# PSUM copy-bank reuse guards on the tensor engine for a hand-synchronised cross-attention plus ternary FFN kernel

A Trainium2 kernel in raw Bass, reviewed for correctness before it was run.

## The reference

~~~python
import numpy as np
import jax
import jax.numpy as jnp
def _softmax(x, axis=-1):
    return jax.nn.softmax(x, axis=axis)
def _gelu(x):
    return jax.nn.gelu(x, approximate=True)
def _silu(x):
    return jax.nn.silu(x)
def _sigmoid(x):
    return jax.nn.sigmoid(x)
def _layernorm(x, axis=-1, eps=1e-05):
    m = jnp.mean(x, axis=axis, keepdims=True)
    v = jnp.var(x, axis=axis, keepdims=True)
    return (x - m) / jnp.sqrt(v + eps)
def _scatter_add(tgt, idx, src, axis=0):
    return tgt.at[idx].add(src)
def _segment_sum(src, seg, n):
    return jax.ops.segment_sum(src, seg, n)
kernel_name = 'mk_xattn_ffn_d1_seqx_r8_ecbbb5'
def setup_inputs(seed: int=0):
    np.random.seed(seed)
    _w = jnp.asarray
    def _rec_inputs():
        import jax
        import jax.numpy as jnp
        _rk = jax.random.key(seed)
        x = -0.000125 + 0.9999 * jax.random.normal(jax.random.fold_in(_rk, 1), (64, 128, 128), jnp.float32)
        _lenS = 128 - jax.random.randint(jax.random.fold_in(_rk, 7), (64,), 0, max(1, 128 // 4) + 1, jnp.int32)
        _lenS2 = 77 - jax.random.randint(jax.random.fold_in(_rk, 8), (64,), 0, max(1, 77 // 4) + 1, jnp.int32)
        _ctx_768P = jax.random.normal(jax.random.fold_in(_rk, 11), (64, 16, 96), jnp.float32)
        _ctx_768c = jax.random.dirichlet(jax.random.fold_in(_rk, 511), 0.3 * jnp.ones((16,), jnp.float32), (64, 77))
        _ctx_768t = jnp.einsum('bsk,bkd->bsd', _ctx_768c, _ctx_768P)
        _ctx_768t = _ctx_768t * jax.lax.rsqrt(jnp.mean(jnp.square(_ctx_768t)) + 1e-12) * 0.953939
        ctx_768 = 0.00272024 + 0.999456 * (_ctx_768t + 0.3 * jax.random.normal(jax.random.fold_in(_rk, 611), (64, 77, 96), jnp.float32))
        return (x, ctx_768)
    x, ctx_768 = _rec_inputs()
    def _L0_xattn_setup():
        import jax, jax.numpy as jnp
        import numpy as np
        HEADS = 16
        DIM_HEAD = 64
        SCALE = DIM_HEAD ** (-0.5)
        QUERY_DIM = 128
        CONTEXT_DIM = 96
        INNER_DIM = HEADS * DIM_HEAD
        key = jax.random.key(seed)
        ks = jax.random.split(key, 7)
        B, Nq, Nk = (8, 512, 77)
        x = jax.random.normal(ks[0], (B, Nq, QUERY_DIM), dtype=jnp.float32)
        context = jax.random.normal(ks[1], (B, Nk, CONTEXT_DIM), dtype=jnp.float32)
        Wq = jax.random.normal(ks[2], (QUERY_DIM, INNER_DIM), dtype=jnp.float32) * QUERY_DIM ** (-0.5)
        Wk = jax.random.normal(ks[3], (CONTEXT_DIM, INNER_DIM), dtype=jnp.float32) * CONTEXT_DIM ** (-0.5)
        Wv = jax.random.normal(ks[4], (CONTEXT_DIM, INNER_DIM), dtype=jnp.float32) * CONTEXT_DIM ** (-0.5)
        Wo = jax.random.normal(ks[5], (INNER_DIM, QUERY_DIM), dtype=jnp.float32) * INNER_DIM ** (-0.5)
        bo = jnp.zeros((QUERY_DIM,), dtype=jnp.float32)
        return {'x': x, 'context': context, 'Wq': Wq, 'Wk': Wk, 'Wv': Wv, 'Wo': Wo, 'bo': bo}
    _L0_xattn_all = _L0_xattn_setup()
    _L0_xattn_in = {k: v for k, v in _L0_xattn_all.items() if k in ('Wq', 'Wk', 'Wv', 'Wo', 'bo')}
    del _L0_xattn_all
    def _L0_ffn_setup():
        import jax, jax.numpy as jnp
        import numpy as np
        HIDDEN = 128
        INNER = 512
        def _weight_quant(w):
            scale = 1.0 / jnp.clip(jnp.mean(jnp.abs(w)), 1e-05)
            wq = jnp.clip(jnp.round(w * scale), -1.0, 1.0) / scale
            return w + jax.lax.stop_gradient(wq - w)
        def _act_quant(x):
            scale = 127.0 / jnp.clip(jnp.max(jnp.abs(x), axis=-1, keepdims=True), 1e-05)
            xq = jnp.clip(jnp.round(x * scale), -128.0, 127.0) / scale
            return x + jax.lax.stop_gradient(xq - x)
        def _bitlinear(x, w):
            return jnp.einsum('bsi,oi->bso', _act_quant(x), _weight_quant(w))
        key = jax.random.key(seed)
        k0, k1, k2, k3 = jax.random.split(key, 4)
        x = jax.random.normal(k0, (4, 256, HIDDEN), dtype=jnp.float32)
        w_gate = jax.random.normal(k1, (INNER, HIDDEN), dtype=jnp.float32) / np.sqrt(HIDDEN)
        w_up = jax.random.normal(k2, (INNER, HIDDEN), dtype=jnp.float32) / np.sqrt(HIDDEN)
        w_down = jax.random.normal(k3, (HIDDEN, INNER), dtype=jnp.float32) / np.sqrt(INNER)
        return {'x': x, 'w_gate': w_gate, 'w_up': w_up, 'w_down': w_down}
    _L0_ffn_all = _L0_ffn_setup()
    _L0_ffn_in = {k: v for k, v in _L0_ffn_all.items() if k in ('w_gate', 'w_up', 'w_down')}
    del _L0_ffn_all
    return {'x': x, 'ctx_768': ctx_768, 'L0_xattn_Wq': _L0_xattn_in['Wq'], 'L0_xattn_Wk': _L0_xattn_in['Wk'], 'L0_xattn_Wv': _L0_xattn_in['Wv'], 'L0_xattn_Wo': _L0_xattn_in['Wo'], 'L0_xattn_bo': _L0_xattn_in['bo'], 'L0_ffn_w_gate': _L0_ffn_in['w_gate'], 'L0_ffn_w_up': _L0_ffn_in['w_up'], 'L0_ffn_w_down': _L0_ffn_in['w_down']}
def reference(x, ctx_768, L0_xattn_Wq, L0_xattn_Wk, L0_xattn_Wv, L0_xattn_Wo, L0_xattn_bo, L0_ffn_w_gate, L0_ffn_w_up, L0_ffn_w_down):
    import jax
    import jax.numpy as jnp
    def _L0_xattn_ref(x, context, Wq, Wk, Wv, Wo, bo):
        import jax, jax.numpy as jnp
        import numpy as np
        HEADS = 16
        DIM_HEAD = 64
        SCALE = DIM_HEAD ** (-0.5)
        QUERY_DIM = 128
        CONTEXT_DIM = 96
        INNER_DIM = HEADS * DIM_HEAD
        B, Nq, _ = x.shape
        Nk = context.shape[1]
        q = x @ Wq
        k = context @ Wk
        v = context @ Wv
        q = q.reshape(B, Nq, HEADS, DIM_HEAD).transpose(0, 2, 1, 3)
        k = k.reshape(B, Nk, HEADS, DIM_HEAD).transpose(0, 2, 1, 3)
        v = v.reshape(B, Nk, HEADS, DIM_HEAD).transpose(0, 2, 1, 3)
        sim = jnp.einsum('bhid,bhjd->bhij', q, k) * SCALE
        attn = jax.nn.softmax(sim, axis=-1)
        out = jnp.einsum('bhij,bhjd->bhid', attn, v)
        out = out.transpose(0, 2, 1, 3).reshape(B, Nq, INNER_DIM)
        return out @ Wo + bo
    def _L0_ffn_ref(x, w_gate, w_up, w_down):
        import jax, jax.numpy as jnp
        import numpy as np
        HIDDEN = 128
        INNER = 512
        def _weight_quant(w):
            scale = 1.0 / jnp.clip(jnp.mean(jnp.abs(w)), 1e-05)
            wq = jnp.clip(jnp.round(w * scale), -1.0, 1.0) / scale
            return w + jax.lax.stop_gradient(wq - w)
        def _act_quant(x):
            scale = 127.0 / jnp.clip(jnp.max(jnp.abs(x), axis=-1, keepdims=True), 1e-05)
            xq = jnp.clip(jnp.round(x * scale), -128.0, 127.0) / scale
            return x + jax.lax.stop_gradient(xq - x)
        def _bitlinear(x, w):
            return jnp.einsum('bsi,oi->bso', _act_quant(x), _weight_quant(w))
        gate = jax.nn.silu(_bitlinear(x, w_gate))
        up = _bitlinear(x, w_up)
        return _bitlinear(gate * up, w_down)
    x = x + _L0_xattn_ref(_layernorm(x, axis=-1), ctx_768, L0_xattn_Wq, L0_xattn_Wk, L0_xattn_Wv, L0_xattn_Wo, L0_xattn_bo)
    x = x + _L0_ffn_ref(_layernorm(x, axis=-1), L0_ffn_w_gate, L0_ffn_w_up, L0_ffn_w_down)
    return x
_drawn_inputs = setup_inputs
def setup_inputs(seed=0):
    import zlib
    import numpy as np
    out = dict(_drawn_inputs(seed))
    spreads = {'L0_xattn_bo': (0.0, 0.1)}
    factors = {}
    for name, (base, spread) in spreads.items():
        noise = np.random.default_rng([zlib.crc32(name.encode()), seed]).standard_normal(out[name].shape)
        drawn = base * np.exp(spread * noise) if base else spread * noise
        out[name] = jnp.asarray(drawn.astype(out[name].dtype))
    for name, factor in factors.items():
        out[name] = (out[name] * factor).astype(out[name].dtype)
    return out
~~~

## The kernel before

This version failed with a data race:

~~~text
PsumBankConflict: PSUM bank conflict (core 0): PE WRITE(copy_ps0) and the earlier Activation READ(copy_ps0) both use PSUM bank 3, partitions 0-31, and nothing orders them: the earlier instruction is Activation instruction #28 and engine PE is only synchronized with Activation instructions through #27. Two engines may not access one 2048-byte PSUM bank within the same 32-partition quadrant at the same time, reads included and whether or not their bytes overlap (here partitions 0-77 on Activation and 0-77 on PE): the bank is one single-ported RAM per partition and the hardware does not arbitrate. On trn2 the NEFF runs to completion and NRT reports TRAINIUM_NC_ERROR_TYPE_PSUM_COLLISION (NRT_EXEC_COMPLETED_WITH_ERR, code 1004), a colliding read can return corrupted data and a colliding Activation or DVE write is mostly dropped; measured for every pairing of a PE write, an Activation read or write and a DVE read or write in one block, clean across quadrants and across banks. Order the two with a semaphore wait, or put them on different banks. (neuron-cc's scheduler fences such pairs, in a pass concourse does not run; Tile serializes the accesses to each PSUM bank.)
Prior Instruction I-755 : ACT Activation wait:S[v_ready]>=2 out=[dt.float32@val_set+512:[[2048, 78], [1, 512]]] in=[dt.float32@copy_ps0_set:[[512, 78], [1, 512]], 0, 1, 0] func=ActivationFunctionType.Copy  update:S[v_copied]++1
[cut]
~~~

~~~python
from contextlib import ExitStack
import concourse.bass as bass
from concourse import mybir
F32 = mybir.dt.float32
F32R = mybir.dt.float32r
BF16 = mybir.dt.bfloat16
ALU = mybir.AluOpType
ACT = mybir.ActivationFunctionType
AX = mybir.AxisListType
BATCHES, TOKENS, DIM = 64, 128, 128
KEYS, CTX_DIM = 77, 96
HEADS, HEAD_DIM = 16, 64
HIDDEN = 512
INNER = HEADS * HEAD_DIM
KP = KEYS + 1
KROWS = 128
GROUP = 4
GROUPS = BATCHES // GROUP
UNROLL = 2 * GROUP
LAG = 4
HC = 4
CHUNKS = HEADS // HC
EPS = 1e-5
QMAX = 127.0
TINY = 1e-5
ROUND = 1.5 * 2.0 ** 23
SCALE = HEAD_DIM ** -0.5
S_COLS = (6 * KP, 6 * KP, 4 * KP)
def later(i, n):
    return not isinstance(i, int) or i >= n
def runs(b):
    return not isinstance(b, int) or 0 <= b < BATCHES
def next_group(i):
    return not isinstance(i, int) or i < BATCHES - GROUP
def has_next(i):
    return not isinstance(i, int) or i < BATCHES - 1
def steps(eng, step):
    for i in range(UNROLL):
        step(i, i, i // GROUP, 0)
    with eng.Fori(1, BATCHES // UNROLL - 1) as turn:
        for j in range(UNROLL):
            step(turn * UNROLL + j, j, turn * 2 + j // GROUP, turn)
    for i in range(BATCHES - UNROLL, BATCHES + LAG):
        step(i, i % UNROLL, i // GROUP, i // UNROLL)
def build(nc, x_d, ctx_d, wq_d, wk_d, wv_d, wo_d, bo_d, wf_d, out_d):
    with ExitStack() as stack:
        def sb(name, shape, dt=F32):
            return stack.enter_context(nc.sbuf_tensor(name, shape, dt))
        def bank(name):
            return stack.enter_context(nc.psum_tensor(name, [128, 512], F32))
        def sem(name):
            return stack.enter_context(nc.semaphore(name))
        at_hi = sb("at_hi", [CTX_DIM, HEADS, DIM], F32R)
        at_lo = sb("at_lo", [CTX_DIM, HEADS, DIM], F32R)
        wv_hi = sb("wv_hi", [CTX_DIM, INNER], F32R)
        wv_lo = sb("wv_lo", [CTX_DIM, INNER], F32R)
        wo = sb("wo", [128, INNER // 128, DIM])
        bo = sb("bo", [128, DIM])
        tern = sb("tern", [128, 3, HIDDEN], BF16)
        ident = sb("ident", [128, 128])
        mean_ones = sb("mean_ones", [128, 128])
        minus_half = sb("minus_half", [128, GROUP])
        eps = sb("eps", [128, GROUP])
        wsum = sb("wsum", [128, 3])
        wmean = sb("wmean", [128, 3])
        wscale = sb("wscale", [128, 3])
        wdeq = sb("wdeq", [128, 3])
        x_in = sb("x_in", [128, 2, GROUP, DIM])
        xn = sb("xn", [128, 2, GROUP, DIM])
        xb = sb("xb", [128, 2, GROUP, DIM])
        ctx_in = sb("ctx_in", [CTX_DIM, 2, GROUP, KP])
        ctx_hi = sb("ctx_hi", [CTX_DIM, 2, GROUP, KP], F32R)
        ctx_lo = sb("ctx_lo", [CTX_DIM, 2, GROUP, KP], F32R)
        g_hi = sb("g_hi", [128, 2, GROUP, HEADS * KP], F32R)
        g_lo = sb("g_lo", [128, 2, GROUP, HEADS * KP], F32R)
        out_sb = sb("out_sb", [128, 2, GROUP, DIM])
        bst1 = sb("bst1", [128, 2, GROUP, 6])
        mv1 = sb("mv1", [128, 2, GROUP, 2])
        rstd1 = sb("rstd1", [128, 2, GROUP])
        xt_hi = sb("xt_hi", [128, 2, TOKENS], F32R)
        xt_lo = sb("xt_lo", [128, 2, TOKENS], F32R)
        rowmax = sb("rowmax", [128, 2, HEADS])
        prob = sb("prob", [128, 2, HEADS, KP])
        prob_t = sb("prob_t", [KROWS, HEADS, TOKENS])
        rowsum = sb("rowsum", [128, 2, HEADS])
        rowrcp = sb("rowrcp", [128, 2, HEADS])
        val = sb("val", [KROWS, 2, INNER])
        ot_sb = sb("ot_sb", [128, INNER])
        x1 = sb("x1", [128, GROUP, DIM])
        bst2 = sb("bst2", [128, 2, 6])
        mv2 = sb("mv2", [128, 2, 2])
        rstd2 = sb("rstd2", [128, 2])
        x2n = sb("x2n", [128, DIM])
        xmax = sb("xmax", [128, 2])
        xstep = sb("xstep", [128, 2])
        xscale = sb("xscale", [128, 2])
        x2r = sb("x2r", [128, DIM])
        x2t = sb("x2t", [128, TOKENS], BF16)
        fdeq = sb("fdeq", [128, 2, 2])
        hdeq = sb("hdeq", [128, 2])
        hbuf = sb("hbuf", [128, 4, HIDDEN])
        th, gs, hh, hr = (hbuf[:, n, :] for n in range(4))
        hmax = sb("hmax", [128, 2])
        hstep = sb("hstep", [128, 2])
        hscale = sb("hscale", [128, 2])
        ddeq = sb("ddeq", [128, 2])
        ht = sb("ht", [128, HIDDEN], BF16)
        wq_raw = prob_t[0:HEAD_DIM, :, :]
        wk_raw = val[0:HEAD_DIM, :, :].rearrange("p a n -> p (a n)")[:, 0:HEADS * CTX_DIM]\
            .rearrange("p (h d) -> p h d", h=HEADS)
        wv_raw = ot_sb[0:CTX_DIM, :]
        wf_raw = hbuf[:, 0:3, :]
        score_ps = stack.enter_context(nc.psum_tensor("score_ps", [128, 3, 512], F32))
        copy_ps = [bank("copy_ps0"), bank("copy_ps1")]
        vec_ps = [bank("vec_ps0"), bank("vec_ps1")]
        g_ps = bank("g_ps")
        COPY_USES = ["pt0", "pt1", "pt2", "pt3", "v0", "ot0", "v1", "ot1", "ht", "gate"]
        VEC_USES = ["y", "x2t", "xnt", "up", "down"]
        def copy_bank(use, j):
            return copy_ps[(COPY_USES.index(use) + j * len(COPY_USES)) % 2]
        def a_bank(c):
            return (copy_ps[0], copy_ps[1], vec_ps[0], g_ps)[c]
        def vec_bank(use, j):
            return vec_ps[(VEC_USES.index(use) + j * len(VEC_USES)) % 2]
        wq_loaded = sem("wq_loaded")
        wk_loaded = sem("wk_loaded")
        wv_loaded = sem("wv_loaded")
        wf_loaded = sem("wf_loaded")
        wo_loaded = sem("wo_loaded")
        bo_loaded = sem("bo_loaded")
        x_loaded = [sem("x_loaded0"), sem("x_loaded1")]
        ctx_loaded = [sem("ctx_loaded0"), sem("ctx_loaded1")]
        out_free = [sem("out_free0"), sem("out_free1")]
        consts = sem("consts")
        ident_ready = sem("ident_ready")
        padded = sem("padded")
        a_ready = sem("a_ready")
        at_hi_done = sem("at_hi_done")
        at_split = sem("at_split")
        wv_hi_done = sem("wv_hi_done")
        wv_split = sem("wv_split")
        wf_summed = sem("wf_summed")
        wmean_ready = sem("wmean_ready")
        wf_step = sem("wf_step")
        tern_ready = sem("tern_ready")
        s_ready = sem("s_ready")
        pt_ready = sem("pt_ready")
        v_ready = sem("v_ready")
        ot_ready = sem("ot_ready")
        ht_ready = sem("ht_ready")
        gate_ready = sem("gate_ready")
        up_ready = sem("up_ready")
        x2t_ready = sem("x2t_ready")
        xnt_ready = sem("xnt_ready")
        y_ready = sem("y_ready")
        down_ready = sem("down_ready")
        g_ready = sem("g_ready")
        pt_copied = sem("pt_copied")
        v_copied = sem("v_copied")
        ot_copied = sem("ot_copied")
        ht_copied = sem("ht_copied")
        gate_tanh_done = sem("gate_tanh_done")
        h_rounded = sem("h_rounded")
        g_hi_done = sem("g_hi_done")
        exp_done = sem("exp_done")
        max_done = sem("max_done")
        s_shifted = sem("s_shifted")
        sum_done = sem("sum_done")
        rcp_done = sem("rcp_done")
        g_split = sem("g_split")
        gate_used = sem("gate_used")
        up_used = sem("up_used")
        hmax_done = sem("hmax_done")
        hstep_done = sem("hstep_done")
        hscale_done = sem("hscale_done")
        bst2_done = sem("bst2_done")
        mv2_done = sem("mv2_done")
        x2n_done = sem("x2n_done")
        xmax_done = sem("xmax_done")
        xstep_done = sem("xstep_done")
        xscale_done = sem("xscale_done")
        x2r_done = sem("x2r_done")
        x2t_copied = sem("x2t_copied")
        xt_hi_done = sem("xt_hi_done")
        xt_split = sem("xt_split")
        y_added = sem("y_added")
        down_added = sem("down_added")
        ctx_hi_done = sem("ctx_hi_done")
        ctx_split = sem("ctx_split")
        bst_seen = sem("bst_seen")
        bst1_done = sem("bst1_done")
        mv1_done = sem("mv1_done")
        p_ready = sem("p_ready")
        var1_done = sem("var1_done")
        rstd1_done = sem("rstd1_done")
        xc_done = sem("xc_done")
        xn_done = sem("xn_done")
        xb_done = sem("xb_done")
        var2_done = sem("var2_done")
        rstd2_done = sem("rstd2_done")
        fdeq_done = sem("fdeq_done")
        hdeq_done = sem("hdeq_done")
        ddeq_done = sem("ddeq_done")
        block = stack.enter_context(nc.Block())
        @block.sync
        def _(sp):
            def load_group(g, p):
                sp.dma_start(x_in[:, p, :, :], x_d[:, bass.ds(g * GROUP, GROUP), :]).then_inc(x_loaded[p], 16)
                sp.dma_start(ctx_in[:, p, :, :], ctx_d[:, bass.ds(g * GROUP, GROUP), :]).then_inc(ctx_loaded[p], 16)
            def load_over(g, p):
                sp.wait_ge(xb_done, g - 1)
                sp.wait_ge(ctx_split, g - 1)
                load_group(g, p)
            def store_group(g, p):
                sp.wait_ge(down_added, g * GROUP + GROUP)
                sp.dma_start(out_d[:, bass.ds(g * GROUP, GROUP), :], out_sb[:, p, :, :]).then_inc(out_free[p], 16)
            for p in range(2):
                sp.sem_inc(out_free[p], 16)
            sp.dma_start(wq_raw, wq_d).then_inc(wq_loaded, 16)
            sp.dma_start(wk_raw, wk_d).then_inc(wk_loaded, 16)
            load_group(0, 0)
            sp.dma_start(wv_raw, wv_d).then_inc(wv_loaded, 16)
            sp.dma_start(bo[:, :], bo_d.broadcast_to([128, DIM])).then_inc(bo_loaded, 16)
            sp.dma_start(wf_raw, wf_d).then_inc(wf_loaded, 16)
            sp.dma_start(wo[:, :, :], wo_d).then_inc(wo_loaded, 16)
            load_group(1, 1)
            load_over(2, 0)
            load_over(3, 1)
            with sp.Fori(2, GROUPS // 2) as pair:
                for p in range(2):
                    load_over(pair * 2 + p, p)
                    store_group(pair * 2 + (p - 4), p)
            for g in range(GROUPS - 4, GROUPS):
                store_group(g, g % 2)
            for p in range(2):
                sp.wait_ge(out_free[p], 16 + 16 * GROUPS // 2)
        @block.gpsimd
        def _(pool):
            pool.memset(ident[:, :], 0.0).then_inc(consts, 1)
            pool.memset(mean_ones[:, :], 1.0 / (DIM * HIDDEN)).then_inc(consts, 1)
            pool.memset(minus_half[:, :], -0.5).then_inc(consts, 1)
            pool.memset(eps[:, :], EPS).then_inc(consts, 1)
            pool.wait_ge(consts, 4)
            pool.affine_select(out=ident[:, :], in_=ident[:, :], compare_op=ALU.not_equal, fill=1.0,
                               base=0, pattern=[[-1, 128]], channel_multiplier=1).then_inc(ident_ready, 1)
            def norm_group(g, p):
                pool.wait_ge(mv1_done, g * GROUP + GROUP)
                pool.tensor_tensor(rstd1[:, p, :], mv1[:, p, :, 1], eps[:, :], ALU.add).then_inc(var1_done, 1)
                pool.wait_ge(var1_done, g + 1)
                pool.tensor_tensor(rstd1[:, p, :], rstd1[:, p, :], minus_half[:, :], ALU.pow)\
                    .then_inc(rstd1_done, 1)
                pool.wait_ge(rstd1_done, g + 1)
                whole = [128, GROUP, DIM]
                pool.tensor_tensor(xn[:, p, :, :], x_in[:, p, :, :], mv1[:, p, :, 0:1].broadcast_to(whole),
                                   ALU.subtract).then_inc(xc_done, 1)
                pool.wait_ge(xc_done, g + 1)
                pool.tensor_tensor(xn[:, p, :, :], xn[:, p, :, :], rstd1[:, p, :].unsqueeze(2).broadcast_to(whole),
                                   ALU.mult).then_inc(xn_done, 1)
            def add_bias(p):
                pool.tensor_tensor(xb[:, p, :, :], x_in[:, p, :, :],
                                   bo[:, :].unsqueeze(1).broadcast_to([128, GROUP, DIM]), ALU.add)\
                    .then_inc(xb_done, 1)
            norm_group(0, 0)
            pool.memset(prob[:, :, :, :], 0.0).then_inc(padded, 1)
            pool.wait_ge(a_ready, HEADS // HC)
            pool.memset(val[:, :, :], 0.0).then_inc(padded, 1)
            pool.memset(prob_t[:, :, :], 0.0).then_inc(padded, 1)
            pool.wait_ge(bo_loaded, 16)
            add_bias(0)
            def step(i, j, g, turn):
                k, p = j % GROUP, (j // GROUP) % 2
                b, q = i - 3, (j - 3) % 2
                if runs(b):
                    pool.wait_ge(mv2_done, b + 1)
                    pool.tensor_tensor(rstd2[:, q:q + 1], mv2[:, q, 1:2], eps[:, 0:1], ALU.add).then_inc(var2_done, 1)
                    pool.wait_ge(var2_done, b + 1)
                    pool.tensor_tensor(rstd2[:, q:q + 1], rstd2[:, q:q + 1], minus_half[:, 0:1], ALU.pow)\
                        .then_inc(rstd2_done, 1)
                if k == 0 and next_group(i):
                    norm_group(g + 1, 1 - p)
                if k == 2 and next_group(i):
                    if later(i, GROUP):
                        pool.wait_ge(y_added, i - 2)
                    add_bias(1 - p)
                if runs(b):
                    pool.wait_ge(xstep_done, b + 1)
                    if later(i, 5):
                        pool.wait_ge(up_used, b - 1)
                    pool.tensor_tensor(fdeq[:, q, :], wdeq[:, 0:2], xstep[:, q:q + 1].broadcast_to([128, 2]), ALU.mult)\
                        .then_inc(fdeq_done, 1)
                    pool.wait_ge(fdeq_done, b + 1)
                    pool.tensor_tensor(hdeq[:, q:q + 1], fdeq[:, q, 0:1], fdeq[:, q, 1:2], ALU.mult)\
                        .then_inc(hdeq_done, 1)
                b, q = i - 4, j % 2
                if runs(b):
                    pool.wait_ge(hstep_done, b + 1)
                    if later(i, 6):
                        pool.wait_ge(down_added, b - 1)
                    pool.tensor_tensor(ddeq[:, q:q + 1], wdeq[:, 2:3], hstep[:, q:q + 1], ALU.mult)\
                        .then_inc(ddeq_done, 1)
                if runs(i):
                    for n, (h0, h1) in enumerate(((0, 12), (12, HEADS))):
                        part = prob[:, j % 2, h0:h1, 0:KEYS]
                        pool.wait_ge(rcp_done, i * 2 + n + 1)
                        pool.tensor_tensor(part, part, rowrcp[:, j % 2, h0:h1].unsqueeze(2)
                                           .broadcast_to([128, h1 - h0, KEYS]), ALU.mult).then_inc(p_ready, 1)
            steps(pool, step)
        @block.scalar
        def _(act):
            for c in range(HEADS // HC):
                act.wait_ge(a_ready, c + 1)
                act.activation(at_hi[:, c * HC:(c + 1) * HC, :], a_bank(c)[0:CTX_DIM, :]
                               .rearrange("p (h d) -> p h d", h=HC), ACT.Copy, scale=SCALE).then_inc(at_hi_done, 1)
            act.wait_ge(wv_loaded, 16)
            act.activation(wv_hi[:, :], wv_raw, ACT.Copy).then_inc(wv_hi_done, 1)
            act.wait_ge(padded, 3)
            def copy_g(n, p, h):
                act.wait_ge(g_ready, n + 1)
                act.activation(g_hi[:, p, :, h * KP:(h + 1) * KP], g_ps[:, 0:GROUP * KP]
                               .rearrange("p (b k) -> p b k", b=GROUP), ACT.Copy).then_inc(g_hi_done, 1)
            for h in range(HEADS):
                copy_g(h, 0, h)
            def step(i, j, g, turn):
                k, p = j % GROUP, (j // GROUP) % 2
                def copy_pt(c):
                    b = i - 1
                    if runs(b):
                        act.wait_ge(pt_ready, b * CHUNKS + c + 1)
                        act.activation(prob_t[0:KP, c * HC:(c + 1) * HC, :], copy_bank(f"pt{c}", j)[0:KP, :]
                                       .rearrange("p (h t) -> p h t", h=HC), ACT.Copy).then_inc(pt_copied, 1)
                def copy_next_g(n):
                    if next_group(i):
                        copy_g(i * GROUP + HEADS + n, 1 - p, k * HC + n)
                def copy_v(n):
                    if runs(i):
                        act.wait_ge(v_ready, i * 2 + n + 1)
                        act.activation(val[0:KP, j % 2, n * 512:(n + 1) * 512], copy_bank(f"v{n}", j)[0:KP, :],
                                       ACT.Copy).then_inc(v_copied, 1)
                def exp_scores(n, h0, h1):
                    if runs(i):
                        act.wait_ge(s_shifted, i * 2 + n + 1)
                        part = prob[:, j % 2, h0:h1, 0:KEYS]
                        act.activation(part, part, ACT.Exp).then_inc(exp_done, 1)
                def copy_ot(n):
                    b = i - 1
                    if runs(b):
                        act.wait_ge(ot_ready, b * 2 + n + 1)
                        act.activation(ot_sb[:, n * 512:(n + 1) * 512], copy_bank(f"ot{n}", j)[:, :], ACT.Copy)\
                            .then_inc(ot_copied, 1)
                exp_scores(0, 0, 12)
                copy_pt(0)
                copy_pt(1)
                exp_scores(1, 12, HEADS)
                copy_next_g(0)
                copy_pt(2)
                copy_pt(3)
                if runs(i - 4):
                    q = j % 2
                    act.wait_ge(hscale_done, i - 3)
                    act.activation(hr, hh, ACT.Copy, scale=hscale[:, q:q + 1], bias=ROUND).then_inc(h_rounded, 1)
                copy_next_g(1)
                copy_v(0)
                copy_ot(0)
                copy_next_g(2)
                copy_v(1)
                copy_ot(1)
                copy_next_g(3)
                if runs(i - 4):
                    act.wait_ge(ht_ready, i - 3)
                    act.activation(ht[:, :], copy_bank("ht", j)[:, :], ACT.Copy, bias=-ROUND).then_inc(ht_copied, 1)
                if runs(i - 3):
                    q = (j - 3) % 2
                    act.wait_ge(gate_ready, i - 2)
                    act.wait_ge(fdeq_done, i - 2)
                    act.activation(th, copy_bank("gate", j)[:, :], ACT.Tanh, scale=fdeq[:, q, 0:1])\
                        .then_inc(gate_tanh_done, 1)
            steps(act, step)
        @block.vector
        def _(dve):
            def split_ctx(g, p, loads):
                dve.wait_ge(ctx_loaded[p], loads * 16)
                dve.tensor_copy(ctx_hi[:, p, :, :], ctx_in[:, p, :, :]).then_inc(ctx_hi_done, 1)
                dve.wait_ge(ctx_hi_done, g + 1)
                dve.tensor_tensor(ctx_lo[:, p, :, :], ctx_in[:, p, :, :], ctx_hi[:, p, :, :].bitcast(F32),
                                  ALU.subtract).then_inc(ctx_split, 1)
            def stats_group(g, p, loads):
                dve.wait_ge(x_loaded[p], loads * 16)
                for k in range(GROUP):
                    dve.bn_stats(bst1[:, p, k, :], x_in[:, p, k, :]).then_inc(bst1_done, 1)
                dve.wait_ge(bst1_done, g * GROUP + GROUP)
                dve.sem_inc(bst_seen, 1)
                for k in range(GROUP):
                    dve.bn_aggr(mv1[:, p, k, :], bst1[:, p, k, :]).then_inc(mv1_done, 1)
            def split_g(n, p, h):
                dve.wait_ge(g_hi_done, n + 1)
                lo, hi = (t[:, p, :, h * KP:(h + 1) * KP] for t in (g_lo, g_hi))
                dve.tensor_tensor(lo, g_ps[:, 0:GROUP * KP].rearrange("p (b k) -> p b k", b=GROUP),
                                  hi.bitcast(F32), ALU.subtract).then_inc(g_split, 1)
            def split_xt(b, use_bank, q):
                dve.wait_ge(xnt_ready, b + 1)
                dve.tensor_copy(xt_hi[:, q, :], use_bank[:, 0:TOKENS]).then_inc(xt_hi_done, 1)
                dve.wait_ge(xt_hi_done, b + 1)
                dve.tensor_tensor(xt_lo[:, q, :], use_bank[:, 0:TOKENS], xt_hi[:, q, :].bitcast(F32),
                                  ALU.subtract).then_inc(xt_split, 1)
            split_ctx(0, 0, 1)
            stats_group(0, 0, 1)
            for c in range(HEADS // HC):
                dve.wait_ge(at_hi_done, c + 1)
                hs = slice(c * HC, (c + 1) * HC)
                dve.scalar_tensor_tensor(at_lo[:, hs, :], a_bank(c)[0:CTX_DIM, :]
                                         .rearrange("p (h d) -> p h d", h=HC), SCALE,
                                         at_hi[:, hs, :].bitcast(F32), ALU.mult, ALU.subtract).then_inc(at_split, 1)
            dve.wait_ge(wv_hi_done, 1)
            dve.tensor_tensor(wv_lo[:, :], wv_raw, wv_hi[:, :].bitcast(F32), ALU.subtract).then_inc(wv_split, 1)
            split_xt(0, vec_bank("xnt", -1), 0)
            dve.wait_ge(wf_loaded, 16)
            dve.tensor_reduce(out=wsum[:, :], in_=wf_raw, axis=AX.X, op=ALU.add, apply_absolute_value=True)\
                .then_inc(wf_summed, 1)
            for h in range(HEADS):
                split_g(h, 0, h)
            dve.wait_ge(wmean_ready, 1)
            dve.tensor_scalar(wmean[:, :], vec_ps[0][:, 0:3], TINY, None, ALU.max).then_inc(wf_step, 1)
            dve.wait_ge(wf_step, 1)
            dve.reciprocal(wscale[:, :], wmean[:, :]).then_inc(wf_step, 1)
            dve.tensor_scalar(wdeq[:, 0:1], wmean[:, 0:1], 0.5, None, ALU.mult).then_inc(wf_step, 1)
            dve.tensor_copy(wdeq[:, 1:3], wmean[:, 1:3]).then_inc(wf_step, 1)
            dve.wait_ge(wf_step, 4)
            for a in range(3):
                dve.tensor_scalar(wf_raw[:, a, :], wf_raw[:, a, :], wscale[:, a:a + 1], ROUND,
                                  ALU.mult, ALU.add).then_inc(wf_step, 1)
            dve.wait_ge(wf_step, 7)
            dve.tensor_scalar(wf_raw, wf_raw, -ROUND, 1.0, ALU.add, ALU.min).then_inc(wf_step, 1)
            dve.wait_ge(wf_step, 8)
            dve.tensor_scalar(tern[:, :, :], wf_raw, -1.0, None, ALU.max).then_inc(tern_ready, 1)
            def step(i, j, g, turn):
                k, p, q = j % GROUP, (j // GROUP) % 2, j % 2
                def h_silu():
                    dve.wait_ge(gate_tanh_done, i - 3)
                    dve.scalar_tensor_tensor(gs, th, 1.0, copy_bank("gate", j - 1)[:, :],
                                             ALU.add, ALU.mult).then_inc(gate_used, 1)
                def h_times_up():
                    dve.wait_ge(gate_used, i - 3)
                    dve.wait_ge(up_ready, i - 3)
                    dve.wait_ge(hdeq_done, i - 3)
                    dve.scalar_tensor_tensor(hh, vec_bank("up", j - 1)[:, :], hdeq[:, q:q + 1], gs,
                                             ALU.mult, ALU.mult).then_inc(up_used, 1)
                def h_max():
                    dve.wait_ge(up_used, i - 3)
                    dve.tensor_reduce(out=hmax[:, q:q + 1], in_=hh, axis=AX.X, op=ALU.max,
                                      apply_absolute_value=True).then_inc(hmax_done, 1)
                def h_step():
                    dve.wait_ge(hmax_done, i - 3)
                    dve.tensor_scalar(hstep[:, q:q + 1], hmax[:, q:q + 1], TINY, 1.0 / QMAX,
                                      ALU.max, ALU.mult).then_inc(hstep_done, 1)
                def h_scale():
                    dve.wait_ge(hstep_done, i - 3)
                    dve.reciprocal(hscale[:, q:q + 1], hstep[:, q:q + 1]).then_inc(hscale_done, 1)
                r = (j - 3) % 2
                def x2_stats():
                    dve.wait_ge(y_added, i - 2)
                    dve.bn_stats(bst2[:, r, :], x1[:, (j - 3) % GROUP, :]).then_inc(bst2_done, 1)
                def x2_mean():
                    dve.wait_ge(bst2_done, i - 2)
                    dve.sem_inc(bst_seen, 1)
                    dve.bn_aggr(mv2[:, r, :], bst2[:, r, :]).then_inc(mv2_done, 1)
                def x2_norm():
                    dve.wait_ge(rstd2_done, i - 2)
                    dve.tensor_scalar(x2n[:, :], x1[:, (j - 3) % GROUP, :], mv2[:, r, 0:1], rstd2[:, r:r + 1],
                                      ALU.subtract, ALU.mult).then_inc(x2n_done, 1)
                def x2_max():
                    dve.wait_ge(x2n_done, i - 2)
                    dve.tensor_reduce(out=xmax[:, r:r + 1], in_=x2n[:, :], axis=AX.X, op=ALU.max,
                                      apply_absolute_value=True).then_inc(xmax_done, 1)
                def x2_step():
                    dve.wait_ge(xmax_done, i - 2)
                    dve.tensor_scalar(xstep[:, r:r + 1], xmax[:, r:r + 1], TINY, 1.0 / QMAX,
                                      ALU.max, ALU.mult).then_inc(xstep_done, 1)
                def x2_scale():
                    dve.wait_ge(xstep_done, i - 2)
                    dve.reciprocal(xscale[:, r:r + 1], xstep[:, r:r + 1]).then_inc(xscale_done, 1)
                def x2_round():
                    dve.wait_ge(xscale_done, i - 2)
                    dve.tensor_scalar(x2r[:, :], x2n[:, :], xscale[:, r:r + 1], ROUND,
                                      ALU.mult, ALU.add).then_inc(x2r_done, 1)
                def s_part(n):
                    if n == 0:
                        ps = score_ps[:, 0:2, 0:6 * KP].rearrange("p c (h k) -> p c h k", k=KP)[:, :, :, 0:KEYS]
                        mx = rowmax[:, q, 0:12].rearrange("p (c h) -> p c h", c=2)
                        pr = prob[:, q, 0:12, 0:KEYS].rearrange("p (c h) k -> p c h k", c=2)
                        return ps, mx, mx.unsqueeze(3).broadcast_to([128, 2, 6, KEYS]), pr
                    ps = score_ps[:, 2, 0:4 * KP].rearrange("p (h k) -> p h k", k=KP)[:, :, 0:KEYS]
                    mx = rowmax[:, q, 12:HEADS]
                    return ps, mx, mx.unsqueeze(2).broadcast_to([128, 4, KEYS]), prob[:, q, 12:HEADS, 0:KEYS]
                def s_max(n):
                    ps, mx, _, _ = s_part(n)
                    dve.wait_ge(s_ready, i * 2 + n + 1)
                    dve.tensor_reduce(out=mx, in_=ps, axis=AX.X, op=ALU.max).then_inc(max_done, 1)
                def s_shift(n):
                    ps, _, mx_b, pr = s_part(n)
                    dve.wait_ge(max_done, i * 2 + n + 1)
                    dve.tensor_tensor(pr, ps, mx_b, ALU.subtract).then_inc(s_shifted, 1)
                def s_sum(n, h0, h1):
                    dve.wait_ge(exp_done, i * 2 + n + 1)
                    dve.tensor_reduce(out=rowsum[:, q, h0:h1], in_=prob[:, q, h0:h1, 0:KEYS], axis=AX.X,
                                      op=ALU.add).then_inc(sum_done, 1)
                def s_reciprocal(n, h0, h1):
                    dve.wait_ge(sum_done, i * 2 + n + 1)
                    dve.reciprocal(rowrcp[:, q, h0:h1], rowsum[:, q, h0:h1]).then_inc(rcp_done, 1)
                def split_next_g(n):
                    if next_group(i):
                        split_g(i * GROUP + HEADS + n, 1 - p, k * HC + n)
                hidden, second, scores = runs(i - 4), runs(i - 3), runs(i)
                if hidden:
                    h_silu()
                    h_times_up()
                if k == 0 and next_group(i):
                    if later(i, 1):
                        dve.wait_ge(v_ready, i * 2)
                    split_ctx(g + 1, 1 - p, turn + j // GROUP + 1)
                if scores:
                    s_max(0)
                    s_shift(0)
                if runs(i - 2):
                    dve.wait_ge(y_ready, i - 1)
                    dve.wait_ge(xb_done, turn * 2 + (j - 2) // GROUP + 1)
                    dve.tensor_tensor(x1[:, (j - 2) % GROUP, :], vec_bank("y", j)[:, 0:DIM],
                                      xb[:, ((j - 2) // GROUP) % 2, (j - 2) % GROUP, :], ALU.add)\
                        .then_inc(y_added, 1)
                if scores:
                    s_max(1)
                if second:
                    x2_stats()
                if scores:
                    s_shift(1)
                if second:
                    x2_mean()
                if hidden:
                    h_max()
                split_next_g(0)
                if hidden:
                    h_step()
                if second:
                    x2_norm()
                if hidden:
                    h_scale()
                if scores:
                    s_sum(0, 0, 12)
                if second:
                    x2_max()
                if scores:
                    s_reciprocal(0, 0, 12)
                split_next_g(1)
                if second:
                    x2_step()
                if scores:
                    s_sum(1, 12, HEADS)
                if second:
                    x2_scale()
                if scores:
                    s_reciprocal(1, 12, HEADS)
                if second:
                    x2_round()
                if k == 0 and next_group(i):
                    stats_group(g + 1, 1 - p, turn + j // GROUP + 1)
                split_next_g(2)
                if second:
                    dve.wait_ge(x2t_ready, i - 2)
                    dve.tensor_scalar(x2t[:, :], vec_bank("x2t", j)[:, 0:TOKENS], -ROUND, None, ALU.add)\
                        .then_inc(x2t_copied, 1)
                if has_next(i):
                    split_xt(i + 1, vec_bank("xnt", j), (j + 1) % 2)
                split_next_g(3)
                if hidden:
                    dve.wait_ge(down_ready, i - 3)
                    dve.wait_ge(ddeq_done, i - 3)
                    if k == 0:
                        dve.wait_ge(out_free[1 - p], (turn + j // GROUP) * 16)
                    dve.scalar_tensor_tensor(out_sb[:, 1 - p, k, :], vec_bank("down", j)[:, 0:DIM], ddeq[:, q:q + 1],
                                             x1[:, k, :], ALU.mult, ALU.add).then_inc(down_added, 1)
            steps(dve, step)
        @block.tensor
        def _(pe):
            pe.wait_ge(wq_loaded, 16)
            pe.wait_ge(wk_loaded, 16)
            for c in range(HEADS // HC):
                for n in range(HC):
                    h = c * HC + n
                    last = pe.matmul(a_bank(c)[0:CTX_DIM, n * DIM:(n + 1) * DIM], wk_raw[:, h, :], wq_raw[:, h, :],
                                     start=True, stop=True)
                last.then_inc(a_ready, 1)
            def transpose_xn(b, p, k, bank_):
                pe.transpose(bank_[:, 0:TOKENS], xn[:, p, k, :], ident[:, :]).then_inc(xnt_ready, 1)
            def make_g(n, p, h):
                if later(n, 1):
                    pe.wait_ge(g_split, n)
                out = g_ps[:, 0:GROUP * KP]
                hi, lo = (t[:, p, :, :].rearrange("p b k -> p (b k)") for t in (ctx_hi, ctx_lo))
                pe.matmul(out, at_hi[:, h, :], hi, start=True, stop=False)
                pe.matmul(out, at_hi[:, h, :], lo, start=False, stop=False)
                pe.matmul(out, at_lo[:, h, :], hi, start=False, stop=True).then_inc(g_ready, 1)
            pe.wait_ge(ident_ready, 1)
            pe.wait_ge(xn_done, 1)
            transpose_xn(0, 0, 0, vec_bank("xnt", -1))
            pe.wait_ge(ctx_split, 1)
            pe.wait_ge(at_split, HEADS // HC)
            for h in range(HEADS):
                make_g(h, 0, h)
            pe.wait_ge(wf_summed, 1)
            pe.matmul(vec_ps[0][:, 0:3], mean_ones[:, :], wsum[:, :], start=True, stop=True).then_inc(wmean_ready, 1)
            pe.wait_ge(wv_split, 1)
            pe.wait_ge(wf_step, 1)
            def step(i, j, g, turn):
                k, p, q = j % GROUP, (j // GROUP) % 2, j % 2
                def copy_free(use):
                    b = i - 1
                    if use in ("pt2", "pt3", "v0", "ot0") and runs(b):
                        pe.wait_ge(pt_copied, b * CHUNKS + {"pt2": 1, "pt3": 2, "v0": 3, "ot0": 4}[use])
                    elif use == "ot1":
                        pe.wait_ge(ot_copied, b * 2 + 1)
                    elif use == "v1":
                        pe.wait_ge(v_copied, i * 2 + 1)
                    elif use == "ht" and runs(i):
                        pe.wait_ge(v_copied, i * 2 + 2)
                    elif use == "ht" and runs(b):
                        pe.wait_ge(pt_copied, b * CHUNKS + 3)
                    elif use == "gate" and runs(b):
                        pe.wait_ge(ot_copied, b * 2 + 2)
                    elif use in ("pt0", "ht") and later(i, 5):
                        pe.wait_ge(ht_copied, i - 4)
                    elif use in ("pt1", "gate") and later(i, 4):
                        pe.wait_ge(gate_used, i - 3)
                def transpose_p(c):
                    b = i - 1
                    if runs(b):
                        copy_free(f"pt{c}")
                        pe.wait_ge(p_ready, b * 2 + (1 if c < 3 else 2))
                        for n in range(HC):
                            last = pe.transpose(copy_bank(f"pt{c}", j)[0:KP, n * TOKENS:(n + 1) * TOKENS],
                                                prob[:, (j - 1) % 2, c * HC + n, :], ident[:, :])
                        last.then_inc(pt_ready, 1)
                def values(n):
                    b = i - 1
                    if runs(b):
                        copy_free(f"ot{n}")
                        pe.wait_ge(pt_copied, b * CHUNKS + 2 * n + 2)
                        pe.wait_ge(v_copied, b * 2 + n + 1)
                        for h in range(n * 8, n * 8 + 8):
                            at, cols = h % 2 * HEAD_DIM, slice(h % 8 // 2 * TOKENS, (h % 8 // 2 + 1) * TOKENS)
                            last = pe.matmul(copy_bank(f"ot{n}", j)[at:at + HEAD_DIM, cols],
                                             val[:, (j - 1) % 2, h * HEAD_DIM:(h + 1) * HEAD_DIM],
                                             prob_t[:, h, :], start=True, stop=True)
                        last.then_inc(ot_ready, 1)
                def make_next_g(n):
                    if next_group(i):
                        if n == 0:
                            pe.wait_ge(ctx_split, g + 2)
                        make_g(i * GROUP + HEADS + n, 1 - p, k * HC + n)
                def make_v(n):
                    if runs(i):
                        copy_free(f"v{n}")
                        out = copy_bank(f"v{n}", j)[0:KP, :]
                        hi, lo = (t[:, p, k, :] for t in (ctx_hi, ctx_lo))
                        cols = slice(n * 512, (n + 1) * 512)
                        pe.matmul(out, hi, wv_hi[:, cols], start=True, stop=False)
                        pe.matmul(out, hi, wv_lo[:, cols], start=False, stop=False)
                        pe.matmul(out, lo, wv_hi[:, cols], start=False, stop=True).then_inc(v_ready, 1)
                if runs(i):
                    pe.wait_ge(xt_split, i + 1)
                    pe.wait_ge(g_split, g * HEADS + HEADS)
                    if later(i, 1):
                        pe.wait_ge(s_shifted, i * 2)
                    at = 0
                    for c, cols in enumerate(S_COLS):
                        out = score_ps[:, c, 0:cols]
                        hi, lo = (t[:, p, k, at:at + cols] for t in (g_hi, g_lo))
                        pe.matmul(out, xt_hi[:, q, :], hi, start=True, stop=False)
                        pe.matmul(out, xt_hi[:, q, :], lo, start=False, stop=False)
                        last = pe.matmul(out, xt_lo[:, q, :], hi, start=False, stop=True)
                        if c > 0:
                            last.then_inc(s_ready, 1)
                        at += cols
                if runs(i - 2):
                    if later(i, 4):
                        pe.wait_ge(up_used, i - 3)
                    if not later(i, 3):
                        pe.wait_ge(wo_loaded, 16)
                    pe.wait_ge(ot_copied, (i - 2) * 2 + 2)
                    for c in range(INNER // 128):
                        last = pe.matmul(vec_bank("y", j)[:, 0:DIM], ot_sb[:, c * 128:(c + 1) * 128], wo[:, c, :],
                                         start=(c == 0), stop=(c == INNER // 128 - 1))
                    last.then_inc(y_ready, 1)
                transpose_p(0)
                transpose_p(1)
                make_next_g(0)
                transpose_p(2)
                transpose_p(3)
                make_next_g(1)
                make_v(0)
                values(0)
                make_next_g(2)
                make_v(1)
                values(1)
                if runs(i - 3):
                    if later(i, 5):
                        pe.wait_ge(down_added, i - 4)
                    pe.wait_ge(x2r_done, i - 2)
                    pe.transpose(vec_bank("x2t", j)[:, 0:TOKENS], x2r[:, :], ident[:, :]).then_inc(x2t_ready, 1)
                if has_next(i):
                    if later(i, 2):
                        pe.wait_ge(y_added, i - 1)
                    pe.wait_ge(xn_done, turn * 2 + (j + 1) // GROUP + 1)
                    transpose_xn(i + 1, ((j + 1) // GROUP) % 2, (j + 1) % GROUP, vec_bank("xnt", j))
                make_next_g(3)
                if runs(i - 4):
                    copy_free("ht")
                    pe.wait_ge(h_rounded, i - 3)
                    for m in range(4):
                        last = pe.transpose(copy_bank("ht", j)[:, m * TOKENS:(m + 1) * TOKENS],
                                            hr[:, m * 128:(m + 1) * 128], ident[:, :])
                    last.then_inc(ht_ready, 1)
                if runs(i - 3):
                    if not later(i, 4):
                        pe.wait_ge(tern_ready, 1)
                    pe.wait_ge(x2t_copied, i - 2)
                    copy_free("gate")
                    pe.matmul(copy_bank("gate", j)[:, :], x2t[:, :], tern[:, 0, :], start=True, stop=True)\
                        .then_inc(gate_ready, 1)
                    pe.matmul(vec_bank("up", j)[:, :], x2t[:, :], tern[:, 1, :], start=True, stop=True)\
                        .then_inc(up_ready, 1)
                if runs(i - 4):
                    if has_next(i):
                        pe.wait_ge(xt_split, i + 2)
                    elif runs(i - 2):
                        pe.wait_ge(y_added, i - 1)
                    else:
                        pe.wait_ge(up_used, i - 3)
                    pe.wait_ge(ht_copied, i - 3)
                    for m in range(4):
                        last = pe.matmul(vec_bank("down", j)[:, 0:DIM], ht[:, m * 128:(m + 1) * 128],
                                         tern[:, 2, m * 128:(m + 1) * 128], start=(m == 0), stop=(m == 3))
                    last.then_inc(down_ready, 1)
            steps(pe, step)
def kernel(x, ctx_768, L0_xattn_Wq, L0_xattn_Wk, L0_xattn_Wv, L0_xattn_Wo, L0_xattn_bo,
           L0_ffn_w_gate, L0_ffn_w_up, L0_ffn_w_down):
    import numpy as np
    from concourse import bacc
    from concourse.bass_utils import run_bass_kernel_spmd
    def arr(a):
        return np.asarray(a)
    ctx = np.zeros((CTX_DIM, BATCHES, KP), np.float32)
    ctx[:, :, :KEYS] = arr(ctx_768).transpose(2, 0, 1)
    arrays = {
        "x": arr(x).transpose(1, 0, 2),
        "ctx": ctx,
        "wq": arr(L0_xattn_Wq).reshape(DIM, HEADS, HEAD_DIM).transpose(2, 1, 0),
        "wk": arr(L0_xattn_Wk).reshape(CTX_DIM, HEADS, HEAD_DIM).transpose(2, 1, 0),
        "wv": arr(L0_xattn_Wv),
        "wo": arr(L0_xattn_Wo).reshape(INNER // 128, 128, DIM).transpose(1, 0, 2),
        "bo": arr(L0_xattn_bo).reshape(1, DIM),
        "wf": np.stack([arr(L0_ffn_w_gate).T, arr(L0_ffn_w_up).T,
                        arr(L0_ffn_w_down).T.reshape(HIDDEN // 128, 128, DIM).transpose(1, 0, 2)
                        .reshape(128, HIDDEN)], axis=1),
    }
    arrays = {name: np.ascontiguousarray(a) for name, a in arrays.items()}
    nc = bacc.Bacc("TRN2", target_bir_lowering=False, num_devices=1)
    ins = [nc.dram_tensor(f"{name}_dram", a.shape, F32, kind="ExternalInput").ap() for name, a in arrays.items()]
    out = nc.dram_tensor("out_dram", (128, BATCHES, DIM), F32, kind="ExternalOutput").ap()
    build(nc, *ins, out)
    done = run_bass_kernel_spmd(nc, [{f"{name}_dram": a for name, a in arrays.items()}], core_ids=[0])
    return np.ascontiguousarray(done.results[0]["out_dram"].transpose(1, 0, 2))
~~~

## The change

The kernel pipelines 64 batches through layernorm, cross-attention and a quantised FFN across all engines with explicit semaphores. Two PSUM banks, `copy_ps0` and `copy_ps1`, are shared in turn by ten uses per step. This version completes `copy_free` for the first steps, where the usual previous occupants (`ht` and `gate`) do not exist yet. There, `pt0` waits for the last value copy of the preceding step and `pt1` waits for the last attention-output copy.

~~~diff
--- before.py
+++ after.py
@@ -628,8 +628,12 @@
                     elif use in ("pt0", "ht") and later(i, 5):
                         pe.wait_ge(ht_copied, i - 4)
                     elif use in ("pt1", "gate") and later(i, 4):
                         pe.wait_ge(gate_used, i - 3)
+                    elif use == "pt0":
+                        pe.wait_ge(v_copied, i * 2)
+                    elif use == "pt1" and later(i, 2):
+                        pe.wait_ge(ot_copied, i * 2 - 2)
                 def transpose_p(c):
                     b = i - 1
                     if runs(b):
                         copy_free(f"pt{c}")
~~~

## The check

The check is the build for the chip, then a run in the instruction-level simulator with its race detector on. The run must end, and the outputs must be finite and agree with the reference within bounds. The ways it can end:

A. it passes
B. a data race: two accesses to the same memory (SBUF, PSUM or DRAM) that nothing orders, a PSUM bank conflict among them
C. a semaphore race: a wait that different increments can meet, or an increment or clear that is not ordered with a wait and can change what the wait sees
D. deadlock or hang: instructions wait on each other for ever, whether the build finds the cycle, the simulator stops, or the run times out
E. NaN or inf turns up in an output or on the way
F. wrong values: finite, but they differ from the reference by more than the check allows
G. a read of memory that was never written or still holds another tile's data, or an access out of bounds
H. the build refuses the kernel: no space, an operand or instruction that the hardware rules do not allow, or a check of the builder such as low-precision accumulation
I. the chip stops the program with an error

## The review, before the run

**Copy banks (least trusted, and the place changed).** `COPY_USES` has ten entries, so the `j` term in `copy_bank` vanishes mod 2. Bank 0 takes pt0, pt2, v0, v1, ht in every step. Bank 1 takes pt1, pt3, ot0, ot1, gate.

Bank 0, step by step:
- pt0 at i>=5 follows ht of step i-1 (batch i-5). `ht_copied >= i-4` is exact.
- pt0 at i=1..4 follows v1 of step i-1, because no ht exists before step 4. The new `pe.wait_ge(v_copied, i * 2)` gives 2, 4, 6, 8, which are the counts after that v1. At i=1 this covers the reported Activation read (`v_ready>=2`).
- pt2 waits for pt0, v0 for pt2 and v1 for v0. ht waits for v1 (`i*2+2`), at i=64 for pt2 (`b*4+3`), and at 65..67 for the previous ht.

Bank 1:
- pt1 at i>=4 follows gate of step i-1. `gate_used >= i-3` is exact, and DVE has already waited on `gate_tanh_done`, so the ACT read is covered.
- pt1 at i=2,3 follows ot1 of step i-1 (batch i-2). The new `ot_copied >= i*2-2` gives 2 and 4, which is right.
- pt1 at i=1 has only the setup use of the bank, closed by `pe.wait_ge(at_split, HEADS // HC)`.
- gate at i=3..64 waits for ot1. At 65 and 66 it waits for `gate_used`.

In the Fori body `later` is always true, so the new branches are emitted only in the peeled head.

**Deadlock from the new waits.** Both wait on ACT copies belonging to step i-1. Their PE producers are issued before step i begins, and ACT needs nothing from PE step i to reach them. No cycle appears.

**Vector banks.** y, xnt and down use bank j%2; x2t and up use the other.
- y waits `up_used >= i-3`. At i=2,3 the prior xnt is covered by `xt_split >= i+1`.
- x2t waits `down_added >= i-4`. At i=3,4 `xt_split` covers it.
- xnt waits `y_added`, up waits `x2t_copied`, and down waits `xt_split >= i+2`.
- In the tail, down waits `y_added` at 63..65 and `up_used` at 66 and 67. All counts match.

**Other PSUM.** `score_ps` is rewritten after `s_shifted >= 2i`. `g_ps` is rewritten after `g_split >= n`, and the ACT and DVE reads of it are ordered by `g_hi_done`.

**SBUF reuse.**
- `prob`, `prob_t`, `val`, `ot_sb`, `xt_*`, `x2t`, `ht`: each rewrite waits on a PE result issued after the old read. Safe.
- `ctx_hi/lo`: `dve.wait_ge(v_ready, i * 2)` covers the last `make_v` of group g-1.
- `xb`: `y_added >= i-2` at k=2 equals 4g. Safe.
- `fdeq` and `hdeq` use `up_used >= b-1`; `ddeq` uses `down_added >= b-1`. Both protect batch b-2.
- `x_in` and `ctx_in` reloads wait `xb_done` and `ctx_split >= g-1`.
- `th` is rewritten only after a gate matmul that itself follows a `gate_used` wait.

**DMA semaphores.** Load counts `turn + j//GROUP + 1` match the loads per slot. `out_free` starts at 16; waits of `(turn + j//GROUP)*16` equal 16 plus the earlier stores in that slot, and the final value is 144. Each semaphore has one store in flight. Priming a DMA semaphore with `sem_inc` is unusual but ordered.

**Uninitialised reads.** Pad rows of `val` and `prob_t` and the pad column of `prob` are memset before use, gated by `padded >= 3`. Score pad columns are written but not read.

**Deadlock, whole step.** ACT, PE and DVE orders interleave consistently for pt, g, v, ot, ht and gate. Pool issues `rstd2` before blocking on `mv1_done`, so DVE can reach `stats_group`.

**Numerics.** The float32r hi/lo products keep three terms. The magic-number rounding stays in fp32 through the transposes. Quantised integers and ternary weights are exact in bf16. The tanh form of SiLU uses `0.5 * wmean`, which is consistent. Rare rounding flips remain the only numerical risk.

Chances: A 84%, B 6%, C 2%, D 2%, E 1%, F 3%, G 1%, H 0.5%, I 0.5%.

Forecast: A

## The result

The version passed the check.

## Why

**What the earlier run settles.** The failed run names an Activation read of `copy_ps0`, Activation instruction #28, with PE synchronized only through #27.

Counting ACT in code order gives 4 `at_hi` copies, 1 `wv_hi` copy and 16 `copy_g`, which is 21. Step 0 then adds two exps (#22, #23), two g copies (#24, #25), v0 (#26), a g copy (#27) and v1 (#28). So #28 is `copy_v(1)` of step 0, which agrees with the printed `v_ready>=2`.

The limit of #27 fits too. The last `make_next_g(3)` of step 0 waits `g_split` 19, which follows the 19th `g_hi_done`, and that copy is #27.

The next PE write to bank 0 is pt0 of step 1, because no `ht` exists before step 4. In the old chain pt0 got no wait for i below 5.

**What closes it.** `pe.wait_ge(v_copied, i * 2)` asks for 2 at i=1, exactly the count after #28. The version with this wait passed.

- Written as `i * 2 - 1`, it would be met by #26, and the same conflict would remain (not run).
- Written as `i * 2 + 2`, it would hang (not run). In PE code `transpose_p(0)` stands before `make_v(1)` of the same step. PE would wait at the former for a copy of what only the latter produces.

**Branch order.** The new pt0 branch stands after `elif use in ("pt0", "ht") and later(i, 5)`. From step 5 on pt0 therefore still waits for `ht_copied`. Placed above it, the new branch would drop that wait from pt0. By the code the `ht` read would still be ordered, because PE's down block in the step before runs `pe.wait_ge(ht_copied, i - 3)`, which in that step asks for the same count (not run).

**The other new trips look already covered.** From step 2 the y block, earlier in PE's step, runs `pe.wait_ge(ot_copied, (i - 2) * 2 + 2)`.

- At i=2 and 3 that is 2 and 4, the same counts as the new pt1 wait `i * 2 - 2`.
- ACT runs `copy_v(1)` before `copy_ot(1)` in each step that has both, so the y wait also covers v1 for pt0 at i=2 to 4. The detector also counts through a chain of waits: PE knew #27 only through DVE.

By this reading, pt0 at i=1 was the single open trip. A version with only that wait was not run.

**Neighbouring resources.**

- `score_ps` is held by `pe.wait_ge(s_shifted, i * 2)`.
- The vector banks alternate by step, because `VEC_USES` has five entries. y follows the last step's up through `pe.wait_ge(up_used, i - 3)`, and x2t follows the last step's down through `pe.wait_ge(down_added, i - 4)`.
- `g_ps` is held by `pe.wait_ge(g_split, n)`. DVE splits only after `g_hi_done`, so both readers are finished.

**What the evidence leaves open.** The failed run prints one conflict, so it does not say whether others stood behind it. The pass shows agreement within bounds but not the margin, so how many quantised values rounded differently is unknown.

## On a chip

The Trainium skill, page "DMA: Bandwidth & Descriptors", says a DMA semaphore must be 0 at its first DMA use, while `sp.sem_inc(out_free[p], 16)` raises `out_free` to 16 before any store; no chip run is shown, so whether that matters here is open. PSUM collisions are also settled only in the simulator's race detector, although the printed error describes the same rule for trn2.

## The review in hindsight

The forecast was right. The deciding step was reducing `copy_bank` to a fixed order per bank and then naming the previous occupant of pt0 and pt1 at every trip: "At i=1 this covers the reported Activation read (`v_ready>=2`)." It also checked the tail, where occupants disappear again, and asked whether the new waits could close a cycle.

Two real gaps remain. It checked the counts of both new branches but did not ask which trips needed them, and did not notice that y's `ot_copied` wait, which it passed over, already gives PE the same counts from step 2. Setting the new waits beside y's would have shown that, by this reading, step 1 was the one trip left open.

It also called the priming of `out_free` "unusual but ordered", without setting it against the documented rule that a DMA semaphore starts at 0. That does not change the simulator result, but it is the point to carry to a chip run.

## What to carry to other kernels

When buffers rotate among several uses, list the occupants of each one trip by trip, head and tail included: a guard written for the steady state can vanish in early steps, where its usual previous occupant does not yet exist. Check that the guard names the last occupant that really ran, and that its count comes after all of that occupant's readers, on every engine that reads it. Check that this count does not depend on work the waiting engine issues later. When a race report gives instruction indices, count them out in code order to find the exact trip.
